# A change to a kernel

A Trainium2 kernel in raw Bass. Each change is traced through the code before it is run; then its result is given, and at the end why.

## The inputs

The reference program's inputs, by name, type and shape:

~~~text
L0_attn_x: float32 [8, 512, 128]
L0_attn_Wqkv: float32 [384, 128]
L0_attn_bqkv: float32 [384]
L0_attn_Wo: float32 [128, 128]
L0_attn_bo: float32 [128]
L0_ffn_Wqkv: float32 [6, 128, 3072]
L0_ffn_q_scale: float32 [6, 64]
L0_ffn_k_scale: float32 [6, 64]
L0_ffn_Wo: float32 [6, 1024, 128]
L0_ffn_ln_g: float32 [6, 128]
L0_ffn_ln_b: float32 [6, 128]
L0_ffn_W1: float32 [6, 128, 682]
L0_ffn_b1: float32 [6, 682]
L0_ffn_W2: float32 [6, 341, 128]
L0_ffn_b2: float32 [6, 128]
~~~

## The kernel

This version passes the check below. Parts that the changes do not touch are left out, as marked.

~~~python
import numpy as np
import concourse.bass as bass
from concourse import mybir
from contextlib import ExitStack
F32 = mybir.dt.float32
BF16 = mybir.dt.bfloat16
I32 = mybir.dt.int32
ALU = mybir.AluOpType
ACT = mybir.ActivationFunctionType
AX = mybir.AxisListType
P = 128
D = 128
BATCH, SEQ = 8, 512
TOKENS = BATCH * SEQ
TILES = TOKENS // P
HEADS = 16
HD = D // HEADS
CH = SEQ // 32
HPT = P // 32
SLOTS = 64
SHIFT_ROW = 6 * HD
DEPTH, DH, WIN = 6, 64, 32
INNER = HEADS * DH
QCH = INNER // P
DIN = int(D * 4 * 2 / 3)
NJ = 3
JW = (DIN + NJ - 1) // NJ
TPB = SEQ // P
# ... lines 29 to 34 stand in the diff
        sem = lambda n: ctx.enter_context(nc.semaphore(n))
        xn = sb("ln_xn", [P, TILES, D])
        stats = sb("ln_stats", [P, TILES, 6])
# ... lines 38 to 40 left out
        bo = sb("ln_bo", [P, D])
        ps = [ctx.enter_context(nc.psum_tensor(f"ln_ps{i}", [P, 4 * P], F32)) for i in range(2)]
# ... lines 43 to 49 left out
        def _(sp):
            x = io["x"].rearrange("(n p) d -> p n d", p=P)
            for c, done in enumerate(x_loaded):
                sp.dma_start(res[:, c * PART:(c + 1) * PART, :], x[:, c * PART:(c + 1) * PART, :]).then_inc(done, 16)
            sp.dma_start(ident[:, :], io["ident"]).then_inc(loaded, 16)
            sp.dma_start(bo[:, :], io["bo_rows"]).then_inc(loaded, 16)
        @block.vector
        def _(dve):
# ... lines 58 to 69 left out
            for i in range(TILES):
                nc.vector.tensor_scalar(xn[:, i, :], res[:, i, :], agg[:, i, 0:1], rstd[:, i:i + 1],
                                        ALU.subtract, ALU.mult).then_inc(xn_done, 1)
            dve.wait_ge(xn_done, TILES)
            dve.wait_ge(loaded, 32)
            nc.vector.tensor_tensor(res[:, :, :], res[:, :, :],
                                    bo[:, None, :].broadcast_to([P, TILES, D]), ALU.add).then_inc(xn_done, 1)
        @block.scalar
        def _(act):
            act.wait_ge(agg_done, TILES + 1)
            nc.scalar.activation(std[:, :], std[:, :], ACT.Sqrt).then_inc(std_done, 1)
            for b in range(BATCH):
                act.wait_ge(transposed, b + 1)
                nc.scalar.copy(xT[:, b, :], ps[b % 2][:, :]).then_inc(moved, 1)
        @block.tensor
        def _(pe):
            pe.wait_ge(loaded, 32)
            for b in range(BATCH):
                pe.wait_ge(xn_done, TPB * (b + 1))
                if b >= 2:
                    pe.wait_ge(moved, b - 1)
                for t in range(TPB):
                    last = nc.tensor.transpose(ps[b % 2][:, t * P:(t + 1) * P], xn[:, TPB * b + t, :], ident[:, :])
                last.then_inc(transposed, 1)
# ... lines 94 to 97 left out
        kind = name.rstrip("0123456789")
# ... lines 99 to 101 left out
def credit(eng, S, events, who):
    for name, (engine, n) in events.items():
        if engine == who:
            eng.sem_inc(S[name], CREDIT * n)
def event_wait(S, events):
    def wait(eng, name, unit, n=0):
        eng.wait_ge(S[name], (unit + CREDIT) * events[name][1] + n + 1)
# ... lines 109 to 112 left out
        for kind, n, back in reversed(order[:at] if ago == 0 else order):
# ... lines 114 to 149 left out
def global_attention(nc, io, res, xT, ident):
    with ExitStack() as ctx:
        sb = lambda n, s, d=F32: ctx.enter_context(nc.sbuf_tensor(n, s, d))
        sem = lambda n: ctx.enter_context(nc.semaphore(n))
        w_qkv = sb("at_wqkv", [P, 3 * P])
        w_o = sb("at_wo", [P, P])
# ... lines 156 to 170 left out
        oT = sb("at_oT", [P, CH, 32])
# ... lines 172 to 175 left out
        ps_o = ctx.enter_context(nc.psum_tensor("at_po", [P, SEQ], F32))
        S = {n: sem("at_" + n) for n in list(AT_EVENTS) + [
            "loaded", "cleared", "ident_done", "biased", "parts_link", "shift_link", "outputs_link", "shift_rows",
            "passed", "kept"]}
        block = ctx.enter_context(nc.Block())
        SCALE = 1.0 / float(np.sqrt(HD))
        wait = event_wait(S, AT_EVENTS)
        def passed(eng):
            eng.sem_inc(S["passed"], 1)
        def slot(kind, n=0):
            return slots[AT_SLOT[kind, n]]
        def units(eng, order, stage):
            def step(s, first, looped):
                for at, (kind, n, back) in enumerate(order):
                    if looped or 0 <= first - back < TILES:
                        before = []
                        if order is AT_PE_ORDER and (kind, n) in AT_SLOT:
                            before = [(k, m, s - ago) for k, m, ago in
                                      forerunners(order, AT_SLOT, at, first, looped, TILES)]
                        stage(kind, n, s - back, (first - back) % 2, before)
            for s in range(2):
                step(s, s, False)
            with eng.Fori(1, TILES // 2) as i:
                step(2 * i, 2, True)
                step(2 * i + 1, 3, True)
            for s in range(TILES, TILES + 2):
                step(s, s, False)
# ... lines 203 to 207 left out
            def stage(kind, n, g, par, before):
                wait(sp, "shift_read", g)
                sp.dma_start(qs[par][SHIFT_ROW:SHIFT_ROW + 3, :, :, :].rearrange("p h c t -> p (h c t)")
                             .rearrange("p (r q) -> p r q", q=P),
                             mT[:, :]).then_inc(S["shift_rows"], 16)
# ... lines 213 to 217 left out
        def _(pool):
# ... lines 219 to 231 left out
            def copy(dst, src):
                return nc.gpsimd.tensor_scalar(dst, src, 1.0, 0.0, ALU.mult, ALU.add)
# ... lines 234 to 237 left out
            def stage(kind, n, g, par, before):
                if kind == "parts":
                    pool.wait_ge(S["biased"], g + 1)
                    wait(pool, "stacked", g - 1)
                    passed(pool)
                    link(copy(part[:, 0], qkv[:, 0:2]), g, 1)
                    link(nc.gpsimd.tensor_tensor(rest[:, :], qkv[:, 0:2], part[:, 0], ALU.subtract), g, 2)
                    passed(pool)
                    link(copy(part[:, 1], rest[:, :]), g, 3)
                    nc.gpsimd.tensor_tensor(part[:, 2], rest[:, :], part[:, 1], ALU.subtract).then_inc(S["parted"], 1)
                else:
                    wait(pool, "parted", g)
                    wait(pool, "stack_filled", g - 1, 3)
                    passed(pool)
                    for side, row, p in ((0, 0, 0), (0, 1, 0), (0, 2, 1), (0, 3, 0), (0, 4, 1), (0, 5, 2),
                                         (1, 0, 0), (1, 1, 1), (1, 2, 0), (1, 3, 2), (1, 4, 1), (1, 5, 0)):
                        last = copy(stack[:, side, :, row * HD:(row + 1) * HD], part[:, p, side, :, :])
                    last.then_inc(S["stacked"], 1)
            units(pool, AT_POOL_ORDER, stage)
        @block.vector
        def _(dve):
# ... lines 259 to 263 left out
            def stage(kind, n, g, par, before):
# ... lines 265 to 277 left out
                elif kind == "values":
                    wait(dve, "proj_read", g)
                    wait(dve, "pv_done", g - 2, 1)
                    for h in range(HPT):
                        for c4 in range(4):
                            last = nc.vector.tensor_copy(
                                vs[par][32 * c4:32 * c4 + 32, h, :, 0:HD],
                                qkv[32 * h:32 * h + 32, 2, :, :].rearrange("p (b c) d -> p b c d", c=4)[:, :, c4, :])
                    last.then_inc(S["v_placed"], 1)
                elif kind == "max":
# ... lines 288 to 290 left out
                    nc.vector.reduce_max(rowmax[:, n:n + 1], slot("max", n)[:, :], AX.X).then_inc(S["max_read"], 1)
# ... lines 292 to 300 left out
                elif kind == "outputs":
                    wait(dve, "pv_done", g, 1)
                    wait(dve, "vals_filled", g - 1)
                    nc.vector.transpose(oT[:, :, :].rearrange("p c d -> p (c d)"), ps_o[:, :]).then_inc(S["o_taken"], 1)
# ... lines 305 to 308 left out
                else:
                    wait(dve, "y_filled", g)
                    nc.vector.tensor_tensor(res[:, g, :], res[:, g, :], slot("y")[:, 0:P], ALU.add).then_inc(S["y_read"], 1)
            units(dve, AT_DVE_ORDER, stage)
        @block.scalar
        def _(act):
            credit(act, S, AT_EVENTS, "act")
            act.wait_ge(S["cleared"], 10)
            def stage(kind, n, g, par, before):
                if kind == "take":
                    wait(act, "proj_filled", g - 1)
                    nc.scalar.copy(xg[:, :], xT[:, :, :].rearrange("p b s -> p (b s)")[:, bass.ts(g, P)]).then_inc(S["x_taken"], 1)
                elif kind == "stack":
                    side, half = n // 2, n % 2
                    wait(act, "stack_filled", g, n)
                    wait(act, "scores_filled", g - 2, 7)
                    dst = (qs, ks)[side][par][0:SLOTS, :, half * 8:half * 8 + 8, :].rearrange("p h c t -> p c h t")
                    src = slot("stack", n)[:, :].bitcast(BF16)[0:SLOTS, :].rearrange("p (c h t) -> p c h t", h=HPT, t=32)
                    nc.scalar.copy(dst, src).then_inc(S["stack_read"], 1)
                elif kind == "shift":
                    wait(act, "shift_filled", g)
                    act.wait_ge(S["shift_rows"], 16 * g)
                    nc.scalar.copy(mT[:, :], slot("shift")[:, 0:P // 2].bitcast(BF16)[0:3 * HPT * 4, :]).then_inc(S["shift_read"], 1)
                elif kind == "exp":
                    wait(act, "scores_filled", g, n)
                    wait(act, "pv_done", g - 1, n // HPT)
                    nc.scalar.activation(probs[n][:, :, :], slot("scores", n)[:, :, :], ACT.Exp,
                                         scale=SCALE).then_inc(S["scores_read"], 1)
                else:
                    wait(act, "vals_filled", g)
                    wait(act, "y_filled", g - 1)
                    nc.scalar.copy(valsT[:, :], slot("vals")[:, 0:P]).then_inc(S["vals_read"], 1)
            units(act, AT_ACT_ORDER, stage)
        @block.tensor
        def _(pe):
            credit(pe, S, AT_EVENTS, "pe")
            pe.wait_ge(S["ident_done"], 1)
            pe.wait_ge(S["cleared"], 10)
            def stage(kind, n, g, par, before):
                for filled, m, unit in before:
                    wait(pe, filled + "_read", unit, m)
                done = S[kind + "_filled"] if kind != "pv" else S["pv_done"]
                if kind == "proj":
                    wait(pe, "x_taken", g)
                    last = nc.tensor.matmul(slot("proj")[:, 0:3 * P], xg[:, :], w_qkv[:, :], start=True, stop=True)
                elif kind == "stack":
                    side, half = n // 2, n % 2
                    wait(pe, "stacked", g)
                    passed(pe)
                    for c in range(8):
                        last = nc.tensor.transpose(slot("stack", n)[:, :].bitcast(BF16)[0:SLOTS, c * P:(c + 1) * P],
                                                   stack[:, side, 8 * half + c, :], ident16[:, :])
                elif kind == "max":
# ... lines 362 to 364 left out
                    last = nc.tensor.matmul(slot("max", n)[:, :],
                                            qs[par][:, h, :, :].rearrange("p c t -> p (c t)")[:, qc * P:(qc + 1) * P],
                                            ks[par][:, h, :, :].rearrange("p c t -> p (c t)"), start=True, stop=True)
                elif kind == "shift":
                    wait(pe, "shift_parted", g)
                    passed(pe)
                    last = nc.tensor.transpose(slot("shift")[:, 0:P // 2].bitcast(BF16)[0:3 * HPT * 4, :],
                                               mpart[:, :, :].rearrange("p a b -> p (a b)"), ident16[:, :])
                elif kind == "scores":
# ... lines 374 to 376 left out
                    for i in range(2):
                        kc = 2 * pair + i
                        last = nc.tensor.matmul(
# ... lines 380 to 382 left out
                elif kind == "pv":
# ... lines 384 to 387 left out
                    for i in range(2):
                        kc = 2 * n + i
                        for h in range(HPT):
                            last = nc.tensor.matmul(ps_o[32 * h:32 * h + 32, :], vs[par][:, h, kc, :],
                                                    probs[n * HPT + h][:, i, :], start=kc == 0, stop=kc == 3)
                elif kind == "vals":
                    wait(pe, "vals_done", g)
                    last = nc.tensor.transpose(slot("vals")[:, 0:P], vals[:, :, :].rearrange("p c d -> p (c d)"), ident[:, :])
                else:
                    wait(pe, "vals_read", g)
                    last = nc.tensor.matmul(slot("y")[:, 0:P], valsT[:, :], w_o[:, :], start=True, stop=True)
# ... lines 399 to 431 stand in the diff
PROJECTIONS = [(kind, n) for kind, n, _ in PE_ORDER if kind in ("q", "k", "v")]
ROTATIONS = [(kind, n) for kind, n, _ in DVE_ORDER if kind.startswith("rotate")]
VTILES = 3
WINDOWS = (0, 2, 1, 3)
def windowed_stack(nc, io, xT, ident):
    with ExitStack() as ctx:
        sb = lambda n, s, d=F32: ctx.enter_context(nc.sbuf_tensor(n, s, d))
        sem = lambda n: ctx.enter_context(nc.semaphore(n))
        w_qkv = sb("w_qkv", [P, 3, INNER])
        w_o = sb("w_o", [P, QCH, D])
# ... lines 442 to 450 left out
        ones = sb("ones", [P, P])
        centring = sb("centring", [P, P])
        zero = sb("zero", [P, 1])
        epsc = sb("epsc", [P, 1])
        xs = sb("xs", [P, SEQ])
        sq = sb("sq", [P, 2, HEADS, DH])
        qk = sb("qk", [P, 2, HEADS, DH])
        mask32 = sq[:, 0].rearrange("p h d -> p (h d)").rearrange("p (a n) -> p a n", a=2)
        cosq = sb("cosq", [P, 2, HEADS, 2, DH // 2])
        sinq = sb("sinq", [P, 2, HEADS, 2, DH // 2])
        ss = sb("ss", [P, 2 * HEADS])
        half_sq = sb("half_sq", [P, 2 * HEADS, DH // 2])
# ... lines 463 to 477 stand in the diff
        sqc = sb("sqc", [P, SEQ])
        gate = sqc[0:JW, :]
        hid = sb("hid", [JW, NJ, SEQ])
        slots = [ctx.enter_context(nc.psum_tensor(f"slot{i}", [P, 2, SEQ], F32)) for i in range(len(SLOTS_OF))]
# ... lines 482 to 490 stand in the diff
            eng.sem_inc(S["passed"], 1)
        def wait_tile(eng, name, unit, t, back=1):
# ... lines 493 to 498 stand in the diff
            return slot(kind, n)[:, :, :].rearrange("p a n -> p (a n)")
        def units(eng, order, stage, layer_start=None, layer_end=None):
            def step(it, l, b, first, looped):
                starts = l if isinstance(b, int) and b == 0 else None
                if starts is not None and layer_start:
                    layer_start(it, l)
                for at, (kind, n, back) in enumerate(order):
                    if looped or 0 <= first - back < DEPTH * BATCH:
                        batch = b if back == 0 else (BATCH - 1 if starts is not None else b - 1)
                        before = []
# ... lines 509 to 515 stand in the diff
            with eng.Fori(1, BATCH) as b:
                step(b, 0, b, 1, True)
            with eng.Fori(1, DEPTH) as l:
                step(l * BATCH, l, 0, BATCH, True)
                with eng.Fori(1, BATCH) as b:
                    step(l * BATCH + b, l, b, BATCH + 1, True)
            step(DEPTH * BATCH, None, BATCH, DEPTH * BATCH, False)
        @block.sync
        def _(sp):
            for t in range(TPB):
# ... lines 526 to 532 stand in the diff
                sp.dma_start(vec[:, :], io["vec"][l]).then_inc(S["w_ff"], 16)
            def layer_start(it, l):
                for i, kind in enumerate("qkv"):
                    wait(sp, kind + "_filled", it - 1, TPB - 1)
                    passed(sp)
                    sp.dma_start(w_qkv[:, i, :], io["w_qkv"][l][:, i * INNER:(i + 1) * INNER]).then_inc(S["w_" + kind], 16)
                    if i == 0:
                        if isinstance(l, int):
                            sp.dma_start(rot[:, :, :, :], io["rot"]).then_inc(S["const_loaded"], 16)
                        sp.dma_start(qks[:, :, :].rearrange("p a n -> p (a n)"), io["qk_scale"][l]).then_inc(S["qks_loaded"], 16)
                if isinstance(l, int):
                    load_ff(0)
            def layer_end(it, l):
# ... lines 546 to 570 stand in the diff
                    wait_tile(pool, "sumsq", unit, t)
                    squares = sq[:, :, :, :].rearrange("p a h (e d) -> p (a h) e d", e=2)
                    nc.gpsimd.tensor_tensor(half_sq[:, :, :], squares[:, :, 0, :], squares[:, :, 1, :],
                                            ALU.add).then_inc(S["folded"], 1)
                else:
                    side = ("add_q", "add_k").index(kind)
                    wait(pool, "qk"[side] + "_read", unit, t)
                    nc.gpsimd.tensor_tensor(cosq[:, side], cosq[:, side], sinq[:, side], ALU.add).then_inc(
                        S["qk"[side] + "_added"], 1)
            units(pool, POOL_ORDER, stage)
        @block.vector
# ... lines 582 to 588 stand in the diff
            dve.wait_ge(S["const_ready"], CONSTS)
            H = DH // 2
            def layer_tables(it, l):
                for name in "qk":
                    wait(dve, name + "_read", it - 1, TPB - 1)
                dve.wait_ge(S["qks_loaded"], 16 * (l + 1))
                for side in range(2):
                    s = qks[:, side, :]
                    nc.vector.tensor_tensor(table[:, :, 2 * side, :], rot[:, :, 2 * side, :],
                                            s[:, None, :].broadcast_to([P, TPB, DH]), ALU.mult)
                    for half in range(2):
                        other = s[:, (1 - half) * H:(2 - half) * H]
                        last = nc.vector.tensor_tensor(
                            table[:, :, 2 * side + 1, half * H:half * H + H], rot[:, :, 2 * side + 1, half * H:half * H + H],
                            other[:, None, :].broadcast_to([P, TPB, H]), ALU.mult)
# ... lines 604 to 612 stand in the diff
                cos, sin = table[:, t, 2 * side, :], table[:, t, 2 * side + 1, :]
                wait(dve, name + "_squared", unit, t)
                wait_tile(dve, name + "_scaled", unit, t)
                nc.vector.tensor_tensor(cosq[:, side].rearrange("p h a d -> p h (a d)"), ps.rearrange("p h a d -> p h (a d)"),
                                        cos[:, None, :].broadcast_to([P, HEADS, DH]), ALU.mult)
                nc.vector.tensor_tensor(
# ... lines 619 to 625 stand in the diff
                if (kind, n) == ROTATIONS[0] and starts is not None:
                    layer_tables(unit, starts)
                if kind in ("rotate_q", "rotate_k"):
# ... lines 629 to 643 left out
                elif kind == "s":
                    wait(dve, "s_filled", unit, n)
                    wait_tile(dve, "r_filled", unit, n)
                    ps = flat("s", n).rearrange("p (s k) -> p s k", k=DH)
                    link(nc.vector.reduce_max(smax[:, :], ps, AX.X), "s")
                    nc.vector.tensor_tensor(prob[:, :, :], ps, smax[:, :, None].broadcast_to([P, HEADS, DH]),
                                            ALU.subtract).then_inc(S["s_read"], 1)
# ... lines 651 to 661 stand in the diff
                    nc.vector.tensor_tensor(x1[:, :], slot("wo")[:, 0, :], xT[:, batch, :], ALU.add).then_inc(S["wo_read"], 1)
                elif kind == "z":
# ... lines 664 to 669 stand in the diff
                elif kind == "y":
# ... lines 671 to 677 stand in the diff
            act.wait_ge(S["const_ready"], CONSTS)
            nc.scalar.preload_act_table_set("natural_log_exp_and_others")
# ... lines 680 to 689 stand in the diff
                    wait_tile(act, "folded", unit, n)
                    nc.scalar.activation(sq[:, "qk".index(name)].rearrange("p h d -> p (h d)"), flat(name, n),
                                         ACT.Square).then_inc(S[name + "_squared"], 1)
                elif kind == "v":
                    old, unit_of = (0, unit) if n == VTILES else ((TPB - 1 if n == 0 else n), unit - 1)
                    for name in ("va", "vb"):
                        wait(act, name + "_filled", unit_of, old)
                    wait_vb(act, unit_of, old)
                    if old + 1 < TPB:
# ... lines 699 to 705 stand in the diff
                    nc.scalar.copy(qT[:, :, :], flat("qT", n).rearrange("p (c n) -> p c n", n=P)).then_inc(S["qT_read"], 1)
                elif kind == "kT":
                    wait(act, "kT_filled", unit, n)
# ... lines 709 to 716 stand in the diff
                elif kind == "r":
                    wait(act, "r_filled", unit, n)
# ... lines 719 to 729 stand in the diff
                    shift_tokens(xs, xT[:, (batch + 1) % BATCH, :], S["xs_ready"])
                elif kind == "shift":
                    wait(act, "wo_read", unit)
                    wait(act, "h_filled", unit - 1, NJ - 1)
                    nc.scalar.mul(xs2[DH:P, 0:1], zero[DH:P, 0:1], 0.0)
                    shift_tokens(xs2, x1, S["xs2_ready"])
                elif kind == "norm":
                    wait(act, "sumsq", unit, n)
                    nc.scalar.activation(logs[:, :], ss[:, :], ACT.Ln).then_inc(S["log_link"], 1)
                    act.wait_ge(S["log_link"], unit * TPB + n + 1)
# ... lines 740 to 742 left out
                elif kind == "square":
                    wait(act, "centre_filled", unit)
                    nc.scalar.activation(sqc[:, :], slot("centre")[:, 0, :], ACT.Square).then_inc(S["centered_sq"], 1)
                elif kind == "root":
                    wait(act, "var_filled", unit)
                    nc.scalar.activation(sqc[:, :], slot("centre")[:, 1, :], ACT.Ln, bias=epsc[:, 0:1]).then_inc(S["rstd_link"], 1)
# ... lines 749 to 754 stand in the diff
                    nc.scalar.preload_act_table(ACT.Gelu)
                elif kind == "to_exp":
                    nc.scalar.preload_act_table_set("natural_log_exp_and_others")
                elif kind == "gate":
                    if n:
                        wait(act, "h_read", unit, n - 1)
# ... lines 761 to 778 stand in the diff
                    nc.tensor.matmul(slot("s", t)[:, r, :], ident16[:, :], mask[:, 0 if t == 0 else 1, :],
                                     start=True, stop=False, skip_group_check=True)
                for a in range(2):
                    for n, w in enumerate(WINDOWS):
# ... lines 783 to 809 stand in the diff
                    if (kind, n) == PROJECTIONS[0]:
                        pe.wait_ge(S["xs_ready"], unit + 1)
                    if n == 0 and starts is not None:
                        pe.wait_ge(S["w_" + kind], 16 * (starts + 1))
                        passed(pe)
                    for i in range(2):
                        last = nc.tensor.matmul(slot(kind, n)[:, i, :], xs[:, n * P:(n + 1) * P],
                                                w_qkv[:, "qkv".index(kind), i * SEQ:(i + 1) * SEQ], start=True, stop=True)
                elif kind in ("qT", "kT"):
                    wait(pe, kind[0] + "_scaled", unit, n)
                    last = transposes(kind, n, qk[:, "qk".index(kind[0])].rearrange("p h d -> p (h d)"))
                elif kind == "s":
                    wait(pe, "qT_read", unit, n)
                    wait(pe, "kT_read", unit, n)
                    last = scores(n)
                elif kind == "r":
                    wait(pe, "probs", unit, n)
                    last = transposes(kind, n, prob[:, :, :].rearrange("p h d -> p (h d)"))
                elif kind in ("va", "vb"):
                    wait(pe, "r_read", unit, n)
# ... lines 830 to 844 stand in the diff
                elif kind == "var":
                    wait(pe, "centered_sq", unit)
                    last = nc.tensor.matmul(slot("centre")[:, 1, :], ones[:, :], sqc[:, :], start=True, stop=True)
                elif kind == "h":
                    wait(pe, "z_ready", unit)
                    for a in (1, 0):
                        last = nc.tensor.matmul(slot("h", n)[0:JW, a, :], w_1[:, a, n, :], z[:, :], start=True, stop=True)
                elif kind == "y":
                    wait(pe, "h_read", unit, NJ - 1)
# ... lines 854 to 860 stand in the diff
        fetched = ctx.enter_context(nc.semaphore("fin_fetched"))
        sem = lambda n: ctx.enter_context(nc.semaphore(n))
        ps = [ctx.enter_context(nc.psum_tensor(f"fin_ps{i}", [P, 4 * P], F32)) for i in range(2)]
        turned, summed, stored = sem("fin_turned"), sem("fin_summed"), sem("fin_stored")
        block = ctx.enter_context(nc.Block())
        @block.tensor
        def _(pe):
            for b in range(BATCH):
                if b >= 2:
                    pe.wait_ge(summed, b - 1)
                for t in range(TPB):
                    last = nc.tensor.transpose(ps[b % 2][:, t * P:(t + 1) * P], xT[:, b, t * P:(t + 1) * P], ident[:, :])
                last.then_inc(turned, 1)
        @block.vector
        def _(dve):
            dve.wait_ge(fetched, 16)
            for b in range(BATCH):
                dve.wait_ge(turned, b + 1)
                r = res[:, TPB * b:TPB * (b + 1), :]
                nc.vector.tensor_tensor(r, r, ps[b % 2][:, :].rearrange("p (t d) -> p t d", d=D), ALU.add).then_inc(summed, 1)
        @block.sync
        def _(sp):
            sp.dma_start(res[:, :, :], io["kept"].rearrange("(n p) d -> p n d", p=P)).then_inc(fetched, 16)
            out = io["out"].rearrange("(n p) d -> p n d", p=P)
            for b in range(BATCH):
                sp.wait_ge(summed, b + 1)
                sp.dma_start(out[:, TPB * b:TPB * (b + 1), :], res[:, TPB * b:TPB * (b + 1), :]).then_inc(stored, 16)
            sp.wait_ge(stored, 16 * BATCH)
def build(nc, io):
    with nc.sbuf_tensor("xT", [P, BATCH, SEQ], F32) as xT, nc.sbuf_tensor("ident", [P, P], F32) as ident:
        with nc.sbuf_tensor("res", [P, TILES, D], F32) as res:
# ... lines 892 to 895 left out
def rotation_tables():
    half = np.arange(0, DH, 2, dtype=np.float64)
# ... lines 898 to 901 left out
    two = lambda a: np.concatenate([a, a], -1)
# ... lines 903 to 905 left out
def window_masks():
# ... lines 907 to 910 left out
    rows = lambda w0: np.tile(np.concatenate([w0, block, block, block], 1), (1, 2))
    return np.ascontiguousarray(np.stack([rows(first), rows(block)], 1).astype(np.float32))
def kernel(**inputs):
# ... lines 914 to 925 left out
    arrays = {
        "x": f["attn_x"].reshape(TOKENS, D),
        "ident": np.eye(P, dtype=np.float32),
        "bo_rows": np.broadcast_to(f["attn_bo"], (P, D)),
        "at_wqkvT": w,
        "at_woT": f["attn_Wo"].T,
        "at_bias": np.broadcast_to(bq, (P, 3 * D)),
        "rot": rotation_tables(),
# ... lines 934 to 940 stand in the diff
        "vec": np.stack([f["ffn_ln_g"], f["ffn_ln_b"], f["ffn_b2"]], 2),
    }
    arrays = {f"in_{k}": np.ascontiguousarray(v) for k, v in arrays.items()}
    nc = bacc.Bacc("TRN2", target_bir_lowering=False, num_devices=1)
    io = {k[3:]: nc.dram_tensor(k, v.shape, F32, kind="ExternalInput").ap() for k, v in arrays.items()}
    io["out"] = nc.dram_tensor("out_0", (TOKENS, D), F32, kind="ExternalOutput").ap()
    io["kept"] = nc.dram_tensor("kept", (TOKENS, D), F32, kind="Internal").ap()
# ... lines 948 to 950 left out
~~~

## The check

Each version is built for the chip and then run in the instruction-level simulator with its race detector on. The run must end, and the outputs must be finite and agree with the reference within bounds. A version can fail by a data race, a semaphore race, a deadlock, NaN or inf, wrong values, a read of memory that it has not written, or a refusal by the build. The simulator fills memory that was never written with NaN and refuses most reads of bytes that still belong to an earlier tile. The race detector takes semaphore waits and drains, with what follows from them, as order. Queue order serves between TensorE's matmuls and transposes, except in the row-tile case below; on another engine it does not order a compute instruction's write after an earlier compute instruction's read, whatever the distance. It also counts as data races, when nothing orders them, two engines on one PSUM bank and 32-partition quadrant, reads included; two matmuls from different row tiles of one tiling mode into one bank and quadrant; and two Pool instructions in which different Q7 cores both read or both write the same 16 partitions, the cores being counted from each operand's start partition. A wait on an engine's compute instruction covers its earlier compute instructions. Most reads of SBUF or PSUM bytes last written under another tensor's name are refused, padding included.

## Change 1, to the kernel above

~~~diff
--- before.py
+++ after.py
@@ -29,6 +29,7 @@
 EPS = 1e-5
 MASKED = -1.0e30
 VA = DH + 1
+PITCH = VA + 1
 def layer_norm_and_transpose(nc, io, res, xT, ident):
     with ExitStack() as ctx:
         sb = lambda n, s, d=F32: ctx.enter_context(nc.sbuf_tensor(n, s, d))
@@ -399,33 +400,33 @@
                 last.then_inc(done, 1)
             units(pe, AT_PE_ORDER, stage)
 PE_ORDER = stages(
-    "o0- r1- s2- q0 kT3- va1- k0 vb1- qT3- r2- o1- s3- va2- vb2- q1 r3- k1 o2- qT0 va3- vb3- kT0 k2 o3- s0 wo- q2 "
-    "v0 centre- qT1 r0 var- v1 kT1 k3 va0 s1 h0- h1- h2- vb0 q3 v2 qT2 y- kT2 v3 ")
+    "k0 vb1- q0 qT3- kT3- va1- r2- s3- va2- k1 vb2- r3- kT0 q1 qT0 vb3- va3- s0 v0 q2 k2 v1 wo- kT1 v2 r0 qT1 k3 "
+    "centre- s1 var- vb0 q3 va0 kT2 v3 h0- qT2 h1- h2- s2 r1 y- ")
 DVE_ORDER = stages(
-    "scale_k3- scale_q3- s2- rotate_q0 va1- vb1- norms0 rotate_k0 s3- va2- vb2- scale_q0 rotate_q1 scale_k0 va3- "
-    "vb3- norms1 rotate_k1 s0 scale_q1 scale_k1 rotate_k2 residual- rotate_q2 norms2 z- va0 s1 scale_q2 hid0- "
-    "scale_k2 hid1- vb0 hid2- rotate_k3 norms3 rotate_q3 y- ")
+    "vb1- rotate_k0 rotate_q0 va1- norms0 turn1- s3- va2- scale_k0 vb2- scale_q0 rotate_k1 turn2- rotate_q1 va3- "
+    "vb3- s0 norms1 turn3- scale_q1 scale_k1 rotate_q2 norms2 residual- rotate_k2 scale_q2 scale_k2 rotate_k3 s1 "
+    "vb0 z- va0 rotate_q3 norms3 hid0- hid1- turn0 hid2- scale_k3 s2 y- scale_q3 ")
 ACT_ORDER = stages(
-    "o0- r1- v3- square_q0 kT3- square_k0 exp2- qT3- r2- norm0 o1- exp3- square_q1 r3- o2- qT0 square_k1 kT0 norm1 o3- "
-    "square_k2 exp0 shift- square_q2 norm2 v0 square- qT1 r0 root- kT1 v1 affine- to_gelu- gate0- square_k3 gate1- gate2- to_exp- exp1 square_q3 "
-    "norm3 v2 qT2 kT2 next ")
+    "r1- v3- exp2- square_k0 square_q0 qT3- kT3- r2- norm0 exp3- square_k1 r3- kT0 qT0 square_q1 v0 exp0 "
+    "square_q2 norm1 square_k2 v1 norm2 kT1 shift- r0 qT1 square_k3 square- v2 root- exp1 square_q3 affine- kT2 "
+    "to_gelu- gate0- qT2 gate1- gate2- to_exp- norm3 next ")
 POOL_ORDER = stages(
-    "add_k3- add_q3- fold0 add_q0 add_k0 fold1 add_q1 add_k1 fold2 add_q2 add_k2 fold3 ")
+    "fold3- add_k3- add_q3- fold0 add_q0 add_k0 fold1 add_k1 add_q1 fold2 add_q2 add_k2 ")
 SP_ORDER = stages(
-    "vb2- vb3- vb0 vb1 ")
+    "vb0 vb1 vb2 vb3 ")
 SLOTS_OF = (
-    "qT0 vb0 v1 qT1 k2 v2 v3 qT3 kT3 s3 r3 h0",
-    "k0 kT0 s0 q1 kT1 s1 q2 qT2 kT2 s2 va3 h2",
-    "va0 o0 va1 o1 va2 o2 q3 vb3 o3 wo centre h1",
-    "q0 v0 r0 k1 r1 vb1 r2 vb2 k3 y",)
+    "q0 s3 kT0 vb3 q2 v2 vb0 kT2 qT2 h2 y",
+    "qT3 va1 va2 r3 qT0 s0 wo r0 centre v3",
+    "vb1 kT3 vb2 q1 v0 v1 kT1 qT1 s1 va0 h0 s2",
+    "k0 r2 k1 va3 k2 k3 q3 h1 r1",)
 FILLS = {"q": (TPB, "dve"), "k": (TPB, "dve"), "v": (TPB, "act"), "qT": (TPB, "act"), "kT": (TPB, "act"),
-         "s": (TPB, "dve"), "r": (TPB, "act"), "va": (TPB, "dve"), "vb": (TPB, "dve"), "o": (TPB, "act"),
+         "s": (TPB, "dve"), "r": (TPB, "act"), "va": (TPB, "dve"), "vb": (TPB, "dve"),
          "wo": (1, "dve"), "centre": (1, "dve"), "h": (NJ, "dve"), "y": (1, "dve")}
 EVENTS = {"q_squared": ("act", TPB), "k_squared": ("act", TPB), "folded": ("pool", TPB), "sumsq": ("dve", TPB),
           "q_added": ("pool", TPB), "k_added": ("pool", TPB), "rooted": ("act", TPB),
           "q_scaled": ("dve", TPB), "k_scaled": ("dve", TPB), "probs": ("act", TPB),
           "xs2_ready": ("act", 1), "centered_sq": ("act", 1), "var_filled": ("pe", 1), "rstd_ready": ("act", 1),
-          "z_ready": ("act", 1), "gates": ("act", NJ)}
+          "z_ready": ("act", 1), "gates": ("act", NJ), "turned": ("dve", TPB)}
 EVENTS.update({kind + "_filled": ("pe", n) for kind, (n, _) in FILLS.items()})
 EVENTS.update({kind + "_read": (engine, n) for kind, (n, engine) in FILLS.items()})
 SLOT = {(kind, n): k for k, names in enumerate(SLOTS_OF) for kind, n, _ in stages(names)}
@@ -463,15 +464,15 @@
         logs = sb("logs", [P, 2 * HEADS])
         ry = sb("ry", [P, 2 * HEADS])
         qT = sb("qT", [P, QCH, P])
-        kT = [sb(f"kT{i}", [P, QCH, WIN + P]) for i in range(2)]
-        va = sb("va", [P, VTILES, HEADS, VA])
-        vb = sb("vb", [P, VTILES, HEADS, VA])
+        kT = [sb(f"kT{i}", [P, QCH, 2, WIN + P]) for i in range(2)]
+        va = sb("va", [P, VTILES, 2, HEADS, VA])
+        vb = sb("vb", [P, VTILES, 2, HEADS, VA])
         prob = sb("prob", [P, HEADS, DH])
         probT = sb("probT", [P, 8, P])
         smax = sb("smax", [P, HEADS])
         rden = sb("rden", [P, 2, 2, 4])
         o = sb("o", [P, 2, 4, 2, DH])
-        oT = sb("oT", [P, QCH, SEQ])
+        oT = sb("oT", [P, TPB, 2, 4, 2, 2, 32])
         x1 = sb("x1", [P, SEQ])
         xs2 = sb("xs2", [P, SEQ])
         z = xs2
@@ -482,9 +483,9 @@
         S = {n: sem("ws_" + n) for n in list(EVENTS) + ["const_loaded", "const_ready", "w_q", "w_k", "w_v", "qks_loaded", "w_ff", "tables",
                                                         "cleared", "xs_ready", "floor_link", "s_link", "va_link", "vb_link", "log_link", "rstd_link", "passed"]}
         vb_ready = [sem(f"ws_vb_ready{t}") for t in range(TPB)]
-        VB_DMAS = [1] + [2] * (TPB - 1)
+        VB_DMAS = [3] + [4] * (TPB - 1)
         W_FF = 5
-        CONSTS = 5
+        CONSTS = 6
         block = ctx.enter_context(nc.Block())
         wait = event_wait(S, EVENTS)
         def passed(eng):
@@ -493,6 +494,10 @@
             wait(eng, name, unit + (t - back) // TPB, (t - back) % TPB)
         def wait_vb(eng, unit, t):
             eng.wait_ge(vb_ready[t], 16 * VB_DMAS[t] * (unit + 2))
+        def wait_ff(eng, starts, layer):
+            if starts is None and layer is not None:
+                eng.wait_ge(S["w_ff"], 16 * W_FF * (layer + 1))
+                passed(eng)
         def slot(kind, n=0):
             return slots[SLOT[kind, n]]
         def flat(kind, n=0):
@@ -509,7 +514,7 @@
                         if order is PE_ORDER and (kind, n) in SLOT:
                             before = [(k, m, it - ago) for k, m, ago in
                                       forerunners(order, SLOT, at, first, looped, DEPTH * BATCH)]
-                        stage(kind, n, it - back, batch, before, starts)
+                        stage(kind, n, it - back, batch, before, starts, l)
                 if starts is not None and layer_end:
                     layer_end(it, l)
             step(0, 0, 0, 0, False)
@@ -526,7 +531,7 @@
                 sp.sem_inc(vb_ready[t], 16 * VB_DMAS[t])
             sp.dma_start(mask32, io["mask"]).then_inc(S["const_loaded"], 16)
             def load_ff(l):
-                sp.dma_start(w_o[:, :, :], io["w_o"][l].rearrange("(c p) n -> p c n", p=P)).then_inc(S["w_ff"], 16)
+                sp.dma_start(w_o[:, :, :].rearrange("p c n -> p (c n)"), io["w_o"][l]).then_inc(S["w_ff"], 16)
                 sp.dma_start(w_1[:, :, :, :].rearrange("p a j n -> p (a j n)"), io["w_1"][l]).then_inc(S["w_ff"], 16)
                 sp.dma_start(w_2[:, :, :], io["w_2"][l].rearrange("(j p) n -> p j n", p=JW)).then_inc(S["w_ff"], 16)
                 sp.dma_start(b_1[:, :, :].rearrange("p a j -> p (a j)"), io["b_1"][l]).then_inc(S["w_ff"], 16)
@@ -546,25 +551,29 @@
                 if not isinstance(l, int):
                     wait(sp, "y_read", it - 1)
                     load_ff(l)
-            def stage(kind, t, unit, batch, before, starts):
+            def stage(kind, t, unit, batch, before, starts, layer):
                 s = t % VTILES
                 wait(sp, "v_read", unit, t)
-                sp.dma_start(vb[32:128, s, :, :], va[0:96, s, :, :]).then_inc(vb_ready[t], 16)
+                sp.dma_start(vb[32:64, s, 0, :, :], va[0:32, s, 0, :, :]).then_inc(vb_ready[t], 16)
+                sp.dma_start(vb[64:96, s, 1, :, :], va[32:64, s, 0, :, :]).then_inc(vb_ready[t], 16)
+                sp.dma_start(vb[96:128, s, 1, :, :], va[64:96, s, 1, :, :]).then_inc(vb_ready[t], 16)
                 if t:
-                    sp.dma_start(vb[0:32, s, :, :], va[96:128, (t - 1) % VTILES, :, :]).then_inc(vb_ready[t], 16)
+                    sp.dma_start(vb[0:32, s, 0, :, :], va[96:128, (t - 1) % VTILES, 1, :, :]).then_inc(vb_ready[t], 16)
             units(sp, SP_ORDER, stage, layer_start, layer_end)
         @block.gpsimd
         def _(pool):
             credit(pool, S, EVENTS, "pool")
             for k in kT:
-                pool.memset(k[:, :, :], 0.0).then_inc(S["cleared"], 1)
+                pool.memset(k[:, :, :, :], 0.0).then_inc(S["cleared"], 1)
             for buffer, value in ((ones, 1.0 / D), (zero, 0.0), (epsc, EPS), (xs, 0.0), (xs2, 0.0)):
                 pool.memset(buffer[:, :], value).then_inc(S["cleared"], 1)
             pool.wait_ge(S["cleared"], 9)
-            nc.gpsimd.tensor_tensor(centring[:, :], ident[:, :], ones[:, :], ALU.subtract).then_inc(S["const_ready"], 1)
+            nc.gpsimd.tensor_tensor(centring[:, :], ident[:, :], ones[:, :], ALU.subtract).then_inc(S["cleared"], 1)
+            pool.wait_ge(S["cleared"], 10)
             for v in (va, vb):
-                pool.memset(v[:, :, :, DH:VA], 1.0).then_inc(S["const_ready"], 1)
-            def stage(kind, t, unit, batch, before, starts):
+                pool.memset(v[0:DH, :, 0, :, DH:VA], 1.0).then_inc(S["const_ready"], 1)
+                pool.memset(v[DH:P, :, 1, :, DH:VA], 1.0).then_inc(S["const_ready"], 1)
+            def stage(kind, t, unit, batch, before, starts, layer):
                 if kind == "fold":
                     for name in "qk":
                         wait(pool, name + "_squared", unit, t)
@@ -582,7 +591,7 @@
         def _(dve):
             credit(dve, S, EVENTS, "dve")
             for v in (va, vb):
-                nc.vector.memset(v[:, :, :, :], 0.0).then_inc(S["cleared"], 1)
+                nc.vector.memset(v[:, :, :, :, :], 0.0).then_inc(S["cleared"], 1)
             dve.wait_ge(S["const_loaded"], 32)
             nc.vector.tensor_copy(mask[:, :, :], mask32).then_inc(S["const_ready"], 1)
             nc.vector.tensor_copy(ident16[:, :], ident[:, :]).then_inc(S["const_ready"], 1)
@@ -604,9 +613,6 @@
                 last.then_inc(S["tables"], 1)
                 dve.wait_ge(S["tables"], l + 1)
                 passed(dve)
-            def layer_end(it, l):
-                dve.wait_ge(S["w_ff"], 16 * W_FF * (l + 1))
-                passed(dve)
             def rotate(side, t, unit):
                 name = "qk"[side]
                 ps = flat(name, t).rearrange("p (h a d) -> p h a d", h=HEADS, a=2)
@@ -619,7 +625,7 @@
                     sinq[:, side], ps[:, :, ::-1, :],
                     sin.rearrange("p (a d) -> p a d", a=2)[:, None, :, :].broadcast_to([P, HEADS, 2, H]),
                     ALU.mult).then_inc(S[name + "_read"], 1)
-            def stage(kind, n, unit, batch, before, starts):
+            def stage(kind, n, unit, batch, before, starts, layer):
                 def link(ins, name):
                     ins.then_inc(S[name + "_link"], 1)
                     dve.wait_ge(S[name + "_link"], unit * TPB + n + 1)
@@ -651,11 +657,17 @@
                 elif kind in ("va", "vb"):
                     a = ("va", "vb").index(kind)
                     wait(dve, kind + "_filled", unit, n)
-                    wait_tile(dve, "o_filled", unit, n)
-                    ps = slot(kind, n)[:, :, 0:4 * VA].rearrange("p v (s d) -> p v s d", d=VA)
+                    wait_tile(dve, "turned", unit, n)
+                    ps = slot(kind, n)[:, :, 0:4 * PITCH].rearrange("p r (w d) -> p r w d", d=PITCH)
                     link(nc.vector.reciprocal(rden[:, a], ps[:, :, :, DH]), kind)
-                    nc.vector.tensor_tensor(o[:, a].rearrange("p (v n) r d -> p v (n r) d", v=2), ps[:, :, :, 0:DH],
+                    nc.vector.tensor_tensor(o[:, a].rearrange("p w r d -> p r w d"), ps[:, :, :, 0:DH],
                                             rden[:, a, :, :, None].broadcast_to([P, 2, 4, DH]), ALU.mult).then_inc(S[kind + "_read"], 1)
+                elif kind == "turn":
+                    for name in ("va", "vb"):
+                        wait(dve, name + "_read", unit, n)
+                    wait(dve, "wo_filled", unit - 1)
+                    nc.vector.transpose(oT[:, n, :, :, :, :, :].rearrange("p a w r e t -> p (a w r e t)"),
+                                        o[:, :, :, :, :].rearrange("p a w r d -> p (a w r d)")).then_inc(S["turned"], 1)
                 elif kind == "residual":
                     wait(dve, "wo_filled", unit)
                     wait(dve, "y_read", unit - 1)
@@ -664,6 +676,7 @@
                     wait(dve, "rstd_ready", unit)
                     nc.vector.tensor_tensor(z[:, :], slot("centre")[:, 0, :], sqc[:, :], ALU.mult).then_inc(S["centre_read"], 1)
                 elif kind == "hid":
+                    wait_ff(dve, starts, layer)
                     wait(dve, "gates", unit, n)
                     nc.vector.scalar_tensor_tensor(out=hid[:, n, :], in0=slot("h", n)[0:JW, 0, :], scalar=b_1[:, 0, n:n + 1],
                                                    in1=gate, op0=ALU.add, op1=ALU.mult).then_inc(S["h_read"], 1)
@@ -671,7 +684,7 @@
                     wait(dve, "y_filled", unit)
                     nc.vector.scalar_tensor_tensor(out=xT[:, batch, :], in0=slot("y")[:, 0, :], scalar=vec[:, 2:3],
                                                    in1=x1[:, :], op0=ALU.add, op1=ALU.add).then_inc(S["y_read"], 1)
-            units(dve, DVE_ORDER, stage, None, layer_end)
+            units(dve, DVE_ORDER, stage)
         @block.scalar
         def _(act):
             credit(act, S, EVENTS, "act")
@@ -680,10 +693,7 @@
             def shift_tokens(dst, src, done):
                 nc.scalar.copy(dst[0:DH, :], src[0:DH])
                 nc.scalar.copy(dst[DH:P, 1:SEQ], src[DH:P, 0:SEQ - 1]).then_inc(done, 1)
-            def layer_end(it, l):
-                act.wait_ge(S["w_ff"], 16 * W_FF * (l + 1))
-                passed(act)
-            def stage(kind, n, unit, batch, before, starts):
+            def stage(kind, n, unit, batch, before, starts, layer):
                 if kind in ("square_q", "square_k"):
                     name = kind[-1]
                     wait(act, name + "_filled", unit, n)
@@ -699,7 +709,8 @@
                         wait_vb(act, unit_of, old + 1)
                     wait(act, "v_filled", unit, n)
                     ps = flat("v", n).rearrange("p (h d) -> p h d", d=DH)
-                    nc.scalar.copy(va[:, n % VTILES, :, 0:DH], ps).then_inc(S["v_read"], 1)
+                    nc.scalar.copy(va[0:DH, n % VTILES, 0, :, 0:DH], ps[0:DH])
+                    nc.scalar.copy(va[DH:P, n % VTILES, 1, :, 0:DH], ps[DH:P]).then_inc(S["v_read"], 1)
                 elif kind == "qT":
                     wait(act, "qT_filled", unit, n)
                     wait_tile(act, "s_filled", unit, n)
@@ -709,8 +720,10 @@
                     wait_tile(act, "s_filled", unit, n)
                     ps = flat("kT", n).rearrange("p (c n) -> p c n", n=P)
                     own, following = kT[n % 2], kT[(n + 1) % 2]
-                    nc.scalar.copy(own[:, :, WIN:WIN + P], ps)
-                    nc.scalar.copy(following[:, :, 0:WIN], ps[:, :, P - WIN:P]).then_inc(S["kT_read"], 1)
+                    for r, rows in enumerate((slice(0, DH), slice(DH, P))):
+                        nc.scalar.copy(own[rows, :, r, WIN:WIN + P], ps[rows])
+                        last = nc.scalar.copy(following[rows, :, r, 0:WIN], ps[rows, :, P - WIN:P])
+                    last.then_inc(S["kT_read"], 1)
                 elif kind == "exp":
                     wait(act, "s_read", unit, n)
                     nc.scalar.activation(prob[:, :, :], prob[:, :, :], ACT.Exp).then_inc(S["probs"], 1)
@@ -719,11 +732,6 @@
                     for name in ("va", "vb"):
                         wait_tile(act, name + "_filled", unit, n)
                     nc.scalar.copy(probT[:, :, :], flat("r", n).rearrange("p (c n) -> p c n", n=P)).then_inc(S["r_read"], 1)
-                elif kind == "o":
-                    wait(act, "o_filled", unit, n)
-                    wait(act, "wo_filled", unit - 1)
-                    nc.scalar.copy(oT[:, :, n * P:(n + 1) * P].rearrange("p c (w n) -> p w c n", n=WIN),
-                                   flat("o", n).rearrange("p (w c n) -> p w c n", w=4, n=WIN)).then_inc(S["o_read"], 1)
                 elif kind == "next":
                     last_kind, last_n = PROJECTIONS[-1]
                     wait(act, last_kind + "_filled", unit, last_n)
@@ -749,6 +757,7 @@
                     act.wait_ge(S["rstd_link"], unit + 1)
                     nc.scalar.activation(sqc[:, :], sqc[:, :], ACT.Exp, scale=-0.5).then_inc(S["rstd_ready"], 1)
                 elif kind == "affine":
+                    wait_ff(act, starts, layer)
                     wait(act, "centre_read", unit)
                     nc.scalar.activation(z[:, :], z[:, :], ACT.Identity, bias=vec[:, 1:2], scale=vec[:, 0:1]).then_inc(S["z_ready"], 1)
                 elif kind == "to_gelu":
@@ -761,18 +770,14 @@
                     wait(act, "h_filled", unit, n)
                     nc.scalar.activation(gate, slot("h", n)[0:JW, 1, :], ACT.Gelu, bias=b_1[:, 1, n:n + 1]).then_inc(S["gates"], 1)
             shift_tokens(xs, xT[:, 0, :], S["xs_ready"])
-            units(act, ACT_ORDER, stage, None, layer_end)
+            units(act, ACT_ORDER, stage)
         @block.tensor
         def _(pe):
             credit(pe, S, EVENTS, "pe")
             pe.wait_ge(S["const_ready"], CONSTS)
-            def layer_end(it, l):
-                pe.wait_ge(S["w_ff"], 16 * W_FF * (l + 1))
-                passed(pe)
-            def transposes(kind, n, src, place=lambda c: c):
+            def transposes(kind, n, src):
                 for c in range(8):
-                    k = place(c)
-                    last = nc.tensor.transpose(flat(kind, n)[:, k * P:(k + 1) * P], src[:, c * P:(c + 1) * P], ident[:, :])
+                    last = nc.tensor.transpose(flat(kind, n)[:, c * P:(c + 1) * P], src[:, c * P:(c + 1) * P], ident[:, :])
                 return last
             def scores(t):
                 for r in range(2):
@@ -783,27 +788,25 @@
                         tok = WIN * w
                         for g in range(4):
                             c = 4 * a + g
-                            for r in range(2):
-                                rows = slice(DH * r, DH * r + DH)
-                                last = nc.tensor.matmul(
-                                    slot("s", t)[32 * g:32 * g + 32, r, (4 * a + n) * DH:(4 * a + n + 1) * DH],
-                                    qT[rows, c, tok:tok + WIN], kT[t % 2][rows, c, tok:tok + 2 * WIN],
-                                    start=False, stop=True, skip_group_check=True)
+                            last = nc.tensor.matmul(
+                                slot("s", t)[32 * g:32 * g + 32, a, :].rearrange("p (r k) -> p r k", r=2)[
+                                    :, :, n * DH:(n + 1) * DH],
+                                qT[:, c, tok:tok + WIN], kT[t % 2][:, c, :, tok:tok + 2 * WIN],
+                                start=False, stop=True, skip_group_check=True)
                 return last
             def products(kind, t):
                 a = ("va", "vb").index(kind)
                 for r in range(2):
                     for n, values in enumerate((vb, va)):
                         for g in range(4):
-                            for v in range(2):
-                                rows = slice(DH * v, DH * v + DH)
-                                last = nc.tensor.matmul(
-                                    slot(kind, t)[32 * g:32 * g + 32, v, (2 * n + r) * VA:(2 * n + r + 1) * VA],
-                                    probT[rows, 4 * r + 2 * a + n, 32 * g:32 * g + 32],
-                                    values[rows, t % VTILES, 2 * (4 * a + g) + r, :],
-                                    start=True, stop=True, skip_group_check=True)
+                            last = nc.tensor.matmul(
+                                slot(kind, t)[32 * g:32 * g + 32, r, 0:4 * PITCH].rearrange("p (w d) -> p w d", d=PITCH)[
+                                    :, n::2, 0:VA],
+                                probT[:, 4 * a + 2 * r + n, 32 * g:32 * g + 32],
+                                values[:, t % VTILES, :, 2 * (4 * a + g) + r, :],
+                                start=True, stop=True, skip_group_check=True)
                 return last
-            def stage(kind, n, unit, batch, before, starts):
+            def stage(kind, n, unit, batch, before, starts, layer):
                 for filled, m, of in before:
                     wait(pe, filled + "_read", of, m)
                 if kind in ("q", "k", "v"):
@@ -830,15 +833,13 @@
                     wait_vb(pe, unit, n)
                     passed(pe)
                     last = products(kind, n)
-                elif kind == "o":
-                    wait(pe, "va_read", unit, n)
-                    wait(pe, "vb_read", unit, n)
-                    last = transposes(kind, n, o[:, :, :, :, :].rearrange("p a w r d -> p (a w r d)"),
-                                      lambda c: 2 * (c % 4) + c // 4)
                 elif kind == "wo":
-                    wait(pe, "o_read", unit, TPB - 1)
+                    wait_ff(pe, starts, layer)
+                    wait(pe, "turned", unit, TPB - 1)
                     for c in range(QCH):
-                        last = nc.tensor.matmul(slot("wo")[:, 0, :], w_o[:, c, :], oT[:, c, :], start=c == 0, stop=c == QCH - 1)
+                        a, r, half = c // 4, c // 2 % 2, c % 2
+                        last = nc.tensor.matmul(slot("wo")[:, 0, :], w_o[:, c, :], oT[:, :, a, :, r, half, :],
+                                                start=c == 0, stop=c == QCH - 1)
                 elif kind == "centre":
                     wait(pe, "xs2_ready", unit)
                     last = nc.tensor.matmul(slot("centre")[:, 0, :], centring[:, :], xs2[:, :], start=True, stop=True)
@@ -854,7 +855,7 @@
                     for j in range(NJ):
                         last = nc.tensor.matmul(slot("y")[:, 0, :], w_2[:, j, :], hid[:, j, :], start=j == 0, stop=j == NJ - 1)
                 last.then_inc(S[kind + "_filled"], 1)
-            units(pe, PE_ORDER, stage, None, layer_end)
+            units(pe, PE_ORDER, stage)
 def add_up(nc, io, xT, ident):
     with ExitStack() as ctx:
         res = ctx.enter_context(nc.sbuf_tensor("fin_res", [P, TILES, D], F32))
@@ -934,7 +935,7 @@
         "mask": window_masks(),
         "w_qkv": f["ffn_Wqkv"],
         "qk_scale": np.broadcast_to(scales, (DEPTH, P, 2 * DH)),
-        "w_o": f["ffn_Wo"],
+        "w_o": f["ffn_Wo"].reshape(DEPTH, 2, 4, 4, 32, D).transpose(0, 2, 4, 1, 3, 5).reshape(DEPTH, P, QCH * D),
         "w_1": w1.reshape(DEPTH, D, 2 * NJ * JW),
         "w_2": w2,
         "b_1": b1.reshape(DEPTH, 2, NJ, JW).transpose(0, 3, 1, 2).reshape(DEPTH, JW, 2 * NJ),
~~~

### Trace

1. Hunks in order.
 - `PITCH = 66`.
 - New orders for PE, DVE, ACT, Pool and SP. `o` leaves the fills and the four two-bank slots. DVE gains event `turned`.
 - `kT` gains a half axis, as do `va` and `vb`. `oT` becomes `[P, TPB, 2, 4, 2, 2, 32]`.
 - `VB_DMAS` 3/4, `CONSTS` 6, `wait_ff` in place of the `layer_end` waits, `layer` passed to stages.
 - `w_o` loaded flat. Three or four 32-row DMAs per `vb` tile. Pool memsets split by halves, with a wait on `cleared` 10.
 - DVE `va`/`vb` re-indexed, `turn` added. ACT `v` and `kT` copy halves, `o` removed.
 - PE scores, products and `wo` re-indexed. Host `w_o` permuted.

2. Space. `kT` goes from 2×5120 to 2×10240 bytes and `va`/`vb` from 2×12480 to 2×24960, so 35200 bytes are added. The printed tensors in this scope, with `xT` 16384 and `ident` 512, come to about 189 KB. The weights, rotation tables, mask and identity on left-out lines, sized from their uses, bring it to about 207000 bytes. The Trainium skill's SBUF page gives about 208 KiB usable, 212992 bytes. The fit is close but holds on this estimate; the left-out declarations cannot be added exactly.

3. Constants. `cleared`: two `kT`, five buffers and two DVE memsets make 9; centring makes 10. `const_ready`: four Pool memsets and two DVE copies make 6, equal to `CONSTS`. Could `v[DH:P, ...]` clash with other Q7 cores? Started at 64, core 0 writes 64-79, where centring used core 4. `pool.wait_ge(S["cleared"], 10)` orders those. All later high-half memsets use the same cores. The first `fold0` waits for squares from ACT, which had waited for all six, so full-height Pool work follows the memsets.

4. Scores. For c=4a+g, the stationary `qT[:, c, tok:tok+32]` has 128 rows and 32 columns. The moving `kT` has 2×64 columns, with zeros in rows 64-127 of half 0 and rows 0-63 of half 1. ACT writes only the matching halves, so the memset zeros stay. The output lies in bank `a` at r·256+n·64, quadrant g. The mask matmul has opened both banks over 512 columns. The mask repeats four blocks twice, so block r·4+n gets window n's mask. All matmuls use one row tile of 128, so no row-tile conflict arises.

5. Products. Prob chunk 4a+2r+n' holds windows 0,2 (n'=0) or 1,3 (n'=1), 64 rows each, since `WINDOWS` is (0,2,1,3). `vb` rows 0-63 are tokens −32..31 and rows 64-127 are 32..95; the DMAs place `va[32:64, s, 0]` at rows 64-95 half 1, and `va[64:96, s, 1]` at 96-127. That is right. `[:, n::2, 0:VA]` sends the halves to windows 0,2 or 1,3. Columns reach 264 of 512. Both n use `start=True`, but columns are disjoint and nothing accumulates later, so cleared bits do no harm. Column 65 of each pitch is never read. For t=0, `vb[0:32]` holds zeros or an old tail; the first-tile mask gives weight zero.

6. Output. DVE reads `p r (w d)`, `rden[:, a]` is (r,w), and `o[:, a]` is rearranged to r,w,d. The 32×32 transpose puts d=32·half+i at partition 32g+i and token t in the column. `oT[:, :, a, :, r, half, :]` has 4·4·32=512 columns in token order. Weight row a·512+g·128+r·64+half·32+i matches `reshape(DEPTH, 2, 4, 4, 32, D).transpose(0, 2, 4, 1, 3, 5)` with c=4a+2r+half.

7. Hazards on `o` and `oT`. Could `va1-` overwrite `o` before `turn0` reads it? `wait_tile(dve, "turned", unit, 1)` waits for `turned` 0. `turn` waits for both reads and for `wo_filled` of unit−1, and PE waits for `turned` 3 before `wo`. For unit 0 the PE credit on `wo_filled` serves.

8. `vb_ready`. Credits are 48 or 64, and each unit adds three or four times 16, so (unit+2)·16·DMAs needs every DMA. Can a later unit's increment meet an older wait? vb1 of unit+1 follows `v_read` of v1, which waited for `vb_ready[1]`, `vb_ready[2]` and `va_filled` 1 of the old unit. v2 does so for 2 and 3. v3 waits for 0 and 1 before slot 0 is overwritten. No increment overtakes a wait.

9. `w_ff`. In step 8 `starts` is set, so unit 7 uses layer 0's weights without a wait. SP reloads after `y_read` of 7, by when every engine has finished with them. Steps 9 to 15 wait for 160. In the last step `layer` is None and the weights were already awaited. Step 0 runs no back stages.

10. Could SP's `vb3` block the layer load? SP at step 8 needs v3 of unit 7, which ACT copies as `r1- v3-` at the head of step 8. Those need r1, va0, vb0 and v3, filled by PE in step 7. SP then loads q, k, v and k0 starts. The FF load follows vb3 of unit 8, freed by ACT early in step 9, before `wo-`, `affine-` and `hid0-` need it. No cycle.

11. The orders, middle trip. k0 needs ACT r1-; kT3- needs DVE vb1-; va1- needs ACT qT3-, after square_q0; r2- needs rotate_k0; s3- needs rotate_q0 and kT3-. r3- needs rotate_k1, preceded by scale_k0, which needs norm0 after r2-; that holds. vb3- needs ACT kT0; v0 needs rotate_q1; q2 needs DVE vb3-; wo- needs s0 and turn3-. r0 needs residual; centre- needs shift and r0; v3 needs z after root-; h0 needs va0; h1 needs rotate_q3; h2 needs qT2; s2 needs hid0; r1 needs hid1; y- needs hid2 after turn0. `fold3-` in the next step feeds nothing earlier than `scale_k3`'s chain; `norms3` precedes hid0, though.

12. Correction of that last point. `fold3-` leads Pool's next step, but Pool has its own queue: after add_k2 it reaches fold3- needing only squares 3 and sumsq 2. ACT issues square_q3 before affine-, so norms3 proceeds without waiting for any other engine's next step.

13. Link counters. va and vb run 1-,2-,3-,0 on DVE, s runs 3-,0,1,2, norms 0..3; each stays consecutive. `PROJECTIONS[0]` is k0 and the last is v3, so `next` follows every read of `xs`. `ROTATIONS[0]` is rotate_k0, where the tables are rebuilt after all old reads.

14. Weighing. The riskiest new accesses are the split Pool memsets, closed by `cleared` 10 and `const_ready` 6, and the `vb` DMAs, closed by the full counts of `vb_ready`. The space estimate is the remaining doubt. The forecast is a pass.

Verdict before the run: it passes the check (chance of passing: 82 in 100).

### Result

The version passed the check. It also gave the right result on a Trainium2 chip.

## Why change 1 passed

A near version failed with a data race:

~~~text
RaceCondition: Serialization hazard (Pool instruction with Q7 core 4 writing SBUF partitions 64-79 then Pool instruction with Q7 core 0 writing SBUF partitions 64-79): the earlier instruction is Pool instruction #535 and engine Pool is only synchronized with Pool instructions through #534 when the current instruction issues; two Q7 cores both reading, or both writing, the same 16 SBUF partitions at the same time can corrupt data and hang the Pool engine (seen on trn2 hardware). Make the Pool engine wait for the earlier instruction's completion before it issues the current one.
Earlier instruction:
[cut]
~~~

From that version to this one (the hunks that bear on the fault; 2 others are left out):

~~~diff
--- before.py
+++ after.py
@@ -486,5 +486,5 @@
         VB_DMAS = [3] + [4] * (TPB - 1)
         W_FF = 5
-        CONSTS = 7
+        CONSTS = 6
         block = ctx.enter_context(nc.Block())
         wait = event_wait(S, EVENTS)
@@ -569,5 +569,6 @@
                 pool.memset(buffer[:, :], value).then_inc(S["cleared"], 1)
             pool.wait_ge(S["cleared"], 9)
-            nc.gpsimd.tensor_tensor(centring[:, :], ident[:, :], ones[:, :], ALU.subtract).then_inc(S["const_ready"], 1)
+            nc.gpsimd.tensor_tensor(centring[:, :], ident[:, :], ones[:, :], ALU.subtract).then_inc(S["cleared"], 1)
+            pool.wait_ge(S["cleared"], 10)
             for v in (va, vb):
                 pool.memset(v[0:DH, :, 0, :, DH:VA], 1.0).then_inc(S["const_ready"], 1)
~~~

The easiest place to break is Pool's start-up. `centring[:, :]` is a full-height Pool write, so core 4 writes partitions 64-79. The memset `v[DH:P, :, 1, :, DH:VA]` starts at partition 64, so its core 0 writes those same partitions.

The message decides the case: two Q7 cores both writing the same 16 partitions need a completion wait between the instructions. The Trainium skill's GPSIMD page agrees that Pool issue order is no barrier between cores.

In the near version `centring` incremented `const_ready`. The only wait before the memsets was `pool.wait_ge(S["cleared"], 9)`, which came before `centring`. The earlier instruction #535, unsynchronized, with core 4 on 64-79, is `centring`: between that wait and the high-half memsets it is the only Pool write that uses core 4. The later one is a high-half memset, since only those start at partition 64.

This version increments `cleared` with `centring` and adds `pool.wait_ge(S["cleared"], 10)`. `CONSTS` drops to 6: four memsets and two DVE copies. `centring` stays covered for PE, because the memsets that feed `const_ready` follow that wait.

The return to full height is also ordered. `fold0` waits for squares from ACT, which first waits for `CONSTS`. The low-half and high-half memsets touch different partitions.

The trace in hindsight. The forecast was right, and for the right cause. Step 3 decided it: it named core 4 against core 0 on 64-79 and the wait that orders them.

Step 11 has one false claim: "r3- needs rotate_k1". In `"qT3 va1 va2 r3 qT0 ..."` r3 follows va2, so it needs the DVE read of va2 and `probs`. rotate_k1 frees k1, ahead of va3, in the slot that starts with k0. Its remark that `fold3-` feeds nothing before scale_k3 is withdrawn by step 12.

The byte counts of step 2 recount correctly (35200 added), but its total of about 207000 rested on left-out declarations. Steps 11 and 12 rested partly on left-out `forerunners` and norms lines. The build settles the space doubt, and the run settles the deadlock doubt.

To carry over. When a full-height Pool instruction is followed by one whose operand starts at another partition, recount the Q7 cores from each start and check for a completion wait between them.
